# A change to a kernel

A Trainium2 kernel in raw Bass. Each change is traced through the code before it is run; then its result is given, and at the end why.

## The inputs

From the reference program:

~~~python
kernel_name = 'mk_conv_seq_d4_conv_nhwc256_r2_38a86e'
~~~

The reference program's inputs, by name, type and shape:

~~~text
x: float32 [64, 32, 32, 128]
L0_conv_w1: float32 [256, 256]
L0_conv_b1: float32 [256]
L0_conv_w2: float32 [256]
L0_conv_b2: float32 []
L0_conv_w_y: float32 [128]
L1_conv_Wq: float32 [128, 16]
L1_conv_bq: float32 [16]
L1_conv_Wk: float32 [128, 16]
L1_conv_bk: float32 [16]
L1_conv_Wv: float32 [128, 128]
L1_conv_bv: float32 [128]
L1_conv_gamma: float32 []
L2_conv_wq: float32 [128, 16]
L2_conv_bq: float32 [16]
L2_conv_wk: float32 [128, 16]
L2_conv_bk: float32 [16]
L2_conv_wv: float32 [128, 128]
L2_conv_bv: float32 [128]
L3_conv_w1: float32 [256, 256]
L3_conv_b1: float32 [256]
L3_conv_w2: float32 [256]
L3_conv_b2: float32 []
L3_conv_w_y: float32 [128]
~~~

## The kernel

This version passes the check below. Parts that the changes do not touch are left out, as marked.

~~~python
import math
from contextlib import ExitStack
import numpy as np
import concourse.bass as bass
from concourse import mybir
F32 = mybir.dt.float32
F32R = mybir.dt.float32r
ALU = mybir.AluOpType
ACT = mybir.ActivationFunctionType
AX_X = mybir.AxisListType.X
P = 128
SIDE = 32
CELLS = SIDE * SIDE
BATCH = 64
HID = 256
DQK = 16
BANK = 512
def spiral_path():
    cy = cx = SIDE // 2
    path, seen = [], set()
    def visit(ring, y, x):
        if 0 <= y < SIDE and 0 <= x < SIDE and (y, x) not in seen:
            seen.add((y, x))
            path.append((ring, y, x))
# ... lines 25 to 36 left out
LATE, OLD, NEW, STEP, EDGE = range(5)
def neighbours(y, x):
    near = ((y - 1, x), (y + 1, x), (y, x - 1), (y, x + 1))
    return [(a, b) for a, b in near if 0 <= a < SIDE and 0 <= b < SIDE]
def levels_of_cells():
    path = spiral_path()
    rank = {(y, x): n for n, (_, y, x) in enumerate(path)}
    level, ring = {}, {}
    for n, (r, y, x) in enumerate(path):
        earlier = [level[c] for c in neighbours(y, x) if rank[c] < n]
        level[y, x] = max(earlier, default=-1 if (y, x) != (0, 0) else 0) + 1
        ring[y, x] = r
    ending = {path[n][1:] for n in range(1, CELLS) if n + 1 == CELLS or path[n + 1][0] != path[n][0]}
    order = sorted(level, key=lambda c: (c in ending, level[c], ring[c]))
    return rank, level, ending, order
RANK, LEVEL, ENDING_CELLS, ORDER = levels_of_cells()
LEVELS = max(LEVEL.values()) + 1
STARTS = [sum(LEVEL[c] < lv and c not in ENDING_CELLS for c in ORDER) for lv in range(LEVELS + 1)]
OWN_LEVEL = [LEVEL[c] for c in ORDER]
CHUNK = 96
TAIL = 114
WINDOW = 452
def chunk_levels():
    first = [0, 2, 6, 8]
    for lv in range(8, TAIL):
        if STARTS[lv + 1] - STARTS[first[-1]] > CHUNK and lv > first[-1]:
            first.append(lv)
    return first + [TAIL]
CHUNKS = chunk_levels()
ENDING = len(CHUNKS) - 1
def chunk_cells(k):
    return slice(STARTS[TAIL], CELLS) if k == ENDING else slice(STARTS[CHUNKS[k]], STARTS[CHUNKS[k + 1]])
def chunk_size(k):
    return chunk_cells(k).stop - chunk_cells(k).start
# ... lines 71 to 79 left out
PLACES, ARENA = chunk_places()
PLACE = [k * CELLS + n for k in range(ENDING + 1) for n in range(chunk_size(k))]
def chunk_of_images(k, base, first, images):
    n = chunk_size(k)
    return slice(base + first * n, base + (first + images) * n)
def earlier_tenants(k):
    mine = range(PLACES[k], PLACES[k] + chunk_size(k))
    return [e for e in range(1, k) if k < ENDING and set(mine) & set(range(PLACES[e], PLACES[e] + chunk_size(e)))]
def wavefront():
    at = {c: PLACE[n] for n, c in enumerate(ORDER)}
# ... lines 90 to 135 left out
GRID, ENDS, SUMS_LATE, SUMS_OLD, SUMS_NEW, STEPS, EDGES, FIRST_READ, LAST_READ = wavefront()
def level_size(lv):
    return STARTS[lv + 1] - STARTS[lv] + (ENDS[lv] is not None)
def positive(engine, semaphore, value):
    if not isinstance(value, int) or value > 0:
        engine.wait_ge(semaphore, value)
IMAGES = 32
GROUPS = BATCH // IMAGES
HALVES = HID // P
WIDE = max(level_size(lv) for lv in range(LEVELS))
NC = ENDING + 1
LAYERS = 2
JOBS = LAYERS * BATCH
MT = CELLS // P
UNITS = 2 * MT
DEEP = 4
PROBS = 4
ROW_GROUP = P // 2
ROW_GROUPS = [slice(0, ROW_GROUP), slice(ROW_GROUP, P)]
COPIES = 3
LOW_COPY = {"q": 0, "k": 1}
TOP_ROW = 54
LN2 = math.log(2.0)
JOIN = 64
WEIGHED = 36
A, B, BOTH = range(3)
STREAMS = (A, B, BOTH)
SPAN = {A: range(JOIN), B: range(JOIN), BOTH: range(JOIN, LEVELS)}
PICTURES = {A: slice(0, IMAGES), B: slice(IMAGES, BATCH), BOTH: slice(0, BATCH)}
def count(c):
    return PICTURES[c].stop - PICTURES[c].start
def wait_loaded(engine, n, g, k, loaded, refilled, last_filled):
    if n == 0 or k not in FIRST_LOADS:
        engine.wait_ge(loaded[g][k], 16 * (n + 1))
    else:
        engine.wait_ge(refilled[g], 16 * len(FIRST_LOADS) * (IMAGES - (g == B)))
        if g == B:
            engine.wait_ge(last_filled, len(FIRST_LOADS))
def levels_done(n, c, lv):
    return n * len(SPAN[c]) + lv + 1 - SPAN[c].start
def late_count(n, c, lv):
    per = [len(SUMS_LATE[v]) for v in SPAN[c]]
    return n * sum(per) + sum(per[:lv - SPAN[c].start])
def step_turns(c, lv):
    return len(STEPS[lv]) * (2 if (c, lv) == (BOTH, JOIN) else 1)
def turn_count(n, c, lv):
    per = [len(SUMS_OLD[v]) + len(SUMS_NEW[v]) + len(EDGES[v]) + (step_turns(c, v) if v > WEIGHED else 0)
           for v in SPAN[c]]
    return n * sum(per) + sum(per[:lv - SPAN[c].start])
def streams_at(lv):
    return (A, B) if lv < JOIN else (BOTH,)
def own_parts(lv):
    n = STARTS[lv + 1] - STARTS[lv]
    return [(0, n, PLACE[STARTS[lv]])] * (n > 0) + ([(n, 1, ENDS[lv])] if ENDS[lv] is not None else [])
def columns(t, c, lv, o=0, k=None):
    n, b = level_size(lv), count(c)
    return t[:, 0:b * n].rearrange("p (b n) -> p b n", b=b)[:, :, o:o + (n if k is None else k)]
def cells(t, c, lv):
    return t[:, PICTURES[c], 0:level_size(lv)]
def first_chunks(lv, first_use):
    return [k for k in range(NC) if min(first_use[chunk_cells(k)]) == lv]
FIRST_LOADS = sorted((k for k in range(NC) if not earlier_tenants(k)),
                     key=lambda k: (min(FIRST_READ[chunk_cells(k)]), -chunk_size(k) if k else -CELLS))
KEPT = sum(chunk_size(k) for k in FIRST_LOADS if k != ENDING)
OPEN = STARTS[CHUNKS[ENDING - 1]]
def is_job(i):
    return 0 <= i < JOBS
def job_layer(i):
    return i // IMAGES % LAYERS
def job_image(i):
    return i // (LAYERS * IMAGES) * IMAGES + i % IMAGES
def half(h):
    return slice(h * BANK, (h + 1) * BANK)
def tile(m):
    return slice(m * P, (m + 1) * P)
def queries_at(g, h):
    return h if g == 0 else 1 - h
def network(nc, ctx, t):
    sb = lambda name, shape, dt=F32: ctx.enter_context(nc.sbuf_tensor(name, shape, dt))
    sem = lambda name: ctx.enter_context(nc.semaphore(name))
    psum = [ctx.enter_context(nc.psum_tensor(f"psum{n}", [P, CELLS], F32)) for n in range(4)]
    inner = [nc.dram_tensor(f"layer{n}_out", [BATCH, P, CELLS], F32, kind="Internal").ap() for n in range(3)]
    scan_weights = [[t[f"L{n}_conv_{w}"] for w in ("w1", "b1", "w2", "b2", "w_y")] for n in (0, 3)]
    heads = [[t[f"L1_conv_{w}"] for w in ("Wq", "bq", "Wk", "bk", "Wv", "bv")],
             [t[f"L2_conv_{w}"] for w in ("wq", "bq", "wk", "bk", "wv", "bv")]]
    shift_row = [nc.dram_tensor(f"shift_row{n}", [2, CELLS], F32, kind="Internal").ap() for n in range(2)]
    arena = sb("arena", [P, BATCH * ARENA])
    def chunk_block(k):
        return arena[:, chunk_of_images(k, BATCH * PLACES[k], 0, BATCH)].rearrange("p (b n) -> p b n", b=BATCH)
    def spot(c, place, w):
        k, n = divmod(place, CELLS)
        return chunk_block(k)[:, PICTURES[c], n:n + w]
    shared = [sb(f"shared{n}", [P, BATCH * WIDE]) for n in range(4)]
    near = [shared[n][:].rearrange("p (b n) -> p b n", b=BATCH) for n in range(2)]
    hidden = [shared[2 + h][:].rearrange("p (b n) -> p b n", b=BATCH) for h in range(HALVES)]
    w1_own = [sb(f"w1_own{n}", [P, HID]) for n in range(2)]
    w1_sum = [sb(f"w1_sum{n}", [P, HID]) for n in range(2)]
    b1_col = [sb(f"b1_col{n}", [P, HALVES]) for n in range(2)]
    w2_col = [sb(f"w2_col{n}", [P, HALVES]) for n in range(2)]
    w2wy = [[sb(f"w2wy{n}_{h}", [P, P]) for h in range(HALVES)] for n in range(2)]
    w2_ratio = [sb(f"w2_ratio{n}", [P, 1]) for n in range(2)]
    signs, choice = sb("signs", [P, HALVES]), sb("choice", [P, 4 + HALVES])
    wy_col = [sb(f"wy_col{n}", [P, 1]) for n in range(2)]
    b2wy = [sb(f"b2wy{n}", [P, 1]) for n in range(2)]
    x = [sb(f"x{n}", [P, CELLS]) for n in range(DEEP)]
    q = [sb(f"q{n}", [P, CELLS], F32R) for n in range(3)]
    k = [sb(f"k{n}", [P, BANK], F32R) for n in range(DEEP)]
    v = [shared[n][:, half(0)] for n in range(2)]
    v_high = [sb(f"v_high{n}", [P, BANK], F32R) for n in range(2)]
    v_low = [sb(f"v_low{n}", [P, BANK], F32R) for n in range(2)]
    probs_high = [sb(f"probs_high{n}", [P, BANK], F32R) for n in range(2)]
    probs_low = [sb(f"probs_low{n}", [P, BANK], F32R) for n in range(2)]
    probs = [shared[2 + n // 2][:, half(n % 2)] for n in range(PROBS)]
    top = [sb(f"top{n}", [P, MT]) for n in range(2)]
    total = [sb(f"total{n}", [P, MT]) for n in range(2)]
    guess = [sb(f"guess{n}", [P, MT]) for n in range(2)]
    shrink = [sb(f"shrink{n}", [P, MT]) for n in range(2)]
    ratio, excess, square, slope, log_sum = (sb(n, [P, MT]) for n in ("ratio", "excess", "square", "slope", "log_sum"))
    shift = [sb(f"shift{n}", [P, 2 * MT], F32R) for n in range(2)]
    turned = [sb(f"turned{n}", [2 * MT, P]) for n in range(2)]
    wq_rows = [sb(f"wq_rows{n}", [P, ROW_GROUP]) for n in range(LAYERS)]
# ... lines 257 to 268 left out
    mix_ps, misc_ps = psum[2][:, half(0)], psum[2][:, half(1)]
    def pre(c, lv, h):
        return psum[c if c != BOTH else 3 * (1 - lv % 2)][:, half(h)]
    def step(c, lv):
        return psum[2][:, half(c)] if c != BOTH else psum[1][:, half(lv % 2)]
# ... lines 274 to 282 left out
    weighed = [sem(f"weighed{c}") for c in (A, B)]
    heads_cleared, ident_filled, heads_in, heads_ready = (sem(n) for n in
                                                          ("heads_cleared", "ident_filled", "heads_in", "heads_ready"))
    x_in = [sem(f"x_in{n}") for n in range(DEEP)]
    out_stored = [sem(f"out_stored{n}") for n in range(DEEP)]
    k_raw, k_high, k_ready = sem("k_raw"), sem("k_high"), sem("k_ready")
    q_raw, q_high, q_ready = sem("q_raw"), sem("q_high"), sem("q_ready")
    v_raw, v_ready, v_rounded = sem("v_raw"), sem("v_ready"), sem("v_rounded")
    probs_rounded, probs_split = sem("probs_rounded"), sem("probs_split")
    rows_ready, row_max, row_summed = sem("rows_ready"), sem("row_max"), sem("row_summed")
    guess_ready, shrink_ready, log_turn, shift_ready = (sem(n) for n in
                                                        ("guess_ready", "shrink_ready", "log_turn", "shift_ready"))
    q_swapped, shift_stored, shift_placed = ([sem(f"{name}{n}") for n in range(2)]
                                             for name in ("q_swapped", "shift_stored", "shift_placed"))
    shift_rows, shift_turned = sem("shift_rows"), sem("shift_turned")
    keys_ready, probs_ready, mixed, out_ready = (sem(n) for n in ("keys_ready", "probs_ready", "mixed", "out_ready"))
    block = ctx.enter_context(nc.Block())
    HEADS_CLEARED = 4 * LAYERS + 2
    HEADS_IN = 16 * ((3 + 3 + 6 + 6 + 2) * LAYERS + 1)
    HEADS_READY = 18
    LOG_TURNS = 11
    @block.sync
    def _(sp):
        def wait_level(g, n, lv):
            c = g if lv < JOIN else BOTH
            sp.wait_ge(updated[c], levels_done(n, c, lv))
# ... lines 309 to 343 left out
        def load_first_images():
            for k in range(ENDING - 1):
                sp.wait_ge(stored[A][k], 16)
            sp.wait_ge(scan_weights_ready, 2 * (2 + HALVES))
            for i in range(DEEP):
                sp.dma_start(x[i][:, 0:OPEN], inner[0][i, :, 0:OPEN]).then_inc(x_in[i], 16)
# ... lines 350 to 371 left out
        def store_image(i):
            if is_job(i):
                sp.wait_ge(out_ready, 2 * i + 2)
                sp.dma_start(inner[job_layer(i) + 1][job_image(i), :, :], x[i % DEEP][:]
                             ).then_inc(out_stored[i % DEEP], 16)
        def swap_queries(i):
            if is_job(i):
                sp.wait_ge(q_ready, i + 1)
                for g in range(2):
                    sp.dma_start(q[i % 3][ROW_GROUPS[g], half(1)].bitcast(F32),
                                 q[i % 3][ROW_GROUPS[1 - g], half(0)].bitcast(F32)).then_inc(q_swapped[i % 2], 16)
        def store_shift(i):
            if is_job(i):
# ... lines 385 to 405 left out
        with nc.allow_non_contiguous_dma(reason="small weight columns"):
# ... lines 407 to 425 left out
            for b in range(DEEP):
                sp.wait_ge(out_stored[b], 16 * (JOBS // DEEP))
            follow(1)
            for g in range(GROUPS):
# ... lines 430 to 432 left out
    def _(pool):
        for n in range(LAYERS):
            nc.gpsimd.memset(wq_rows[n][:], 0.0).then_inc(heads_cleared, 1)
            nc.gpsimd.memset(wk_rows[n][:], 0.0).then_inc(heads_cleared, 1)
            nc.gpsimd.memset(bq_rows[n][:], 0.0).then_inc(heads_cleared, 1)
            nc.gpsimd.memset(bk_rows[n][:], 0.0).then_inc(heads_cleared, 1)
        nc.gpsimd.memset(ident[:], 0.0).then_inc(heads_cleared, 1)
        pool.wait_ge(heads_cleared, 4 * LAYERS + 1)
        nc.gpsimd.affine_select(out=ident[:], in_=ident[:], compare_op=ALU.not_equal, fill=1.0,
                                base=0, pattern=[[-1, P]], channel_multiplier=1).then_inc(heads_cleared, 1)
        def late_sums(n, c, lv):
            for g in (A, B) if c == BOTH else (c,):
                for k in first_chunks(lv, FIRST_READ):
                    wait_loaded(pool, n, g, k, loaded, refilled, last_filled)
            if lv >= 2:
                for e in STREAMS if c == BOTH else (c,):
                    if lv - 2 in SPAN[e]:
                        pool.wait_ge(pre_ready[e], levels_done(n, e, lv - 2) * HALVES)
            turn = late_count(n, c, lv)
            for o, w, s0, s1 in SUMS_LATE[lv]:
                out = near[lv % 2][:, PICTURES[c], o:o + w]
                if s0 is None:
                    pool.wait_ge(late_ready[c], turn)
                in0 = out if s0 is None else spot(c, s0, w)
                nc.gpsimd.tensor_tensor(out, in0, spot(c, s1, w), ALU.add
                                        ).then_inc(late_ready[c], 1)
                turn += 1
        def split_probs(i, u):
            if is_job(i):
                n = UNITS // 2 * i + u // 2
                pool.wait_ge(probs_rounded, n + 1)
                nc.gpsimd.tensor_tensor(probs_low[n % 2][:], probs[u % PROBS], probs_high[n % 2][:], ALU.subtract
                                        ).then_inc(probs_split, 1)
        def log_sums(i):
            if not is_job(i):
                return
            turn = LOG_TURNS * i
            pool.wait_ge(shrink_ready, i + 1)
            nc.gpsimd.tensor_tensor(ratio[:], shrink[i % 2][:], total[i % 2][:], ALU.mult).then_inc(log_turn, 1)
            pool.wait_ge(log_turn, turn + 1)
            nc.gpsimd.tensor_scalar(excess[:], ratio[:], -1.0, None, ALU.add).then_inc(log_turn, 1)
            nc.gpsimd.tensor_tensor(log_sum[:], top[i % 2][:], guess[i % 2][:], ALU.subtract).then_inc(log_turn, 1)
            pool.wait_ge(log_turn, turn + 3)
            nc.gpsimd.tensor_tensor(square[:], excess[:], excess[:], ALU.mult).then_inc(log_turn, 1)
            nc.gpsimd.tensor_scalar(slope[:], excess[:], -0.25, 1.0 / 3.0, ALU.mult, ALU.add).then_inc(log_turn, 1)
            pool.wait_ge(log_turn, turn + 5)
            nc.gpsimd.tensor_tensor(slope[:], slope[:], excess[:], ALU.mult).then_inc(log_turn, 1)
        def shift_values(i):
            if not is_job(i):
                return
            turn = LOG_TURNS * i + 6
            high, low = shift[i % 2][:, 0:MT], shift[i % 2][:, MT:2 * MT]
            pool.wait_ge(log_turn, turn)
            nc.gpsimd.tensor_scalar(slope[:], slope[:], -0.5, None, ALU.add).then_inc(log_turn, 1)
            nc.gpsimd.tensor_tensor(log_sum[:], log_sum[:], excess[:], ALU.subtract).then_inc(log_turn, 1)
            pool.wait_ge(log_turn, turn + 2)
            nc.gpsimd.tensor_tensor(slope[:], slope[:], square[:], ALU.mult).then_inc(log_turn, 1)
            pool.wait_ge(log_turn, turn + 3)
            nc.gpsimd.tensor_tensor(ratio[:], log_sum[:], slope[:], ALU.subtract).then_inc(log_turn, 1)
            pool.wait_ge(log_turn, turn + 4)
            positive(pool, shift_rows, i - 1)
            nc.gpsimd.tensor_copy(high, ratio[:]).then_inc(log_turn, 1)
            pool.wait_ge(log_turn, turn + 5)
            nc.gpsimd.tensor_tensor(low, ratio[:], high, ALU.subtract).then_inc(shift_ready, 1)
        def scan(n):
            for lv in range(LEVELS):
                for c in streams_at(lv):
                    late_sums(n, c, lv)
        scan(0)
        for j in range(-3, JOBS + 1):
            for s in range(MT):
                split_probs(j, 2 * s + 1)
                if s == 2:
                    log_sums(j + 1)
                if s == 3:
                    shift_values(j + 1)
        pool.wait_ge(mixed, UNITS * JOBS)
        scan(1)
    @block.vector
    def _(dve):
        def larger_first(n):
            turn = n * 36
            rows = x[DEEP - 1][:, n * HID:(n + 1) * HID]
            part = [x[DEEP - 2][:, tile(m)] for m in range(6)]
            negated = x[DEEP - 2][:, 0:HID]
            nc.vector.tensor_scalar(negated, rows, -1.0, None, ALU.mult).then_inc(weights_turn, 1)
# ... lines 519 to 523 left out
            dve.wait_ge(weights_turn, turn + 2)
            nc.vector.tensor_tensor(part[0], rows[:, tile(1)], rows[:, tile(0)], ALU.is_gt).then_inc(weights_turn, 1)
            nc.vector.tensor_tensor(choice[:, 0:1], signs[:, 1:2], signs[:, 0:1], ALU.is_gt).then_inc(weights_turn, 1)
            dve.wait_ge(weights_turn, turn + 4)
            nc.vector.tensor_scalar(part[1], part[0], -1.0, 1.0, ALU.mult, ALU.add).then_inc(weights_turn, 1)
            nc.vector.tensor_scalar(choice[:, 1:2], choice[:, 0:1], -1.0, 1.0, ALU.mult, ALU.add
                                    ).then_inc(weights_turn, 1)
            turn += 6
            for w in (w1_own[n], w1_sum[n]):
                dve.wait_ge(weights_turn, turn)
                first, second = w[:, tile(0)], w[:, tile(1)]
                nc.vector.tensor_tensor(part[2], first, part[1], ALU.mult).then_inc(weights_turn, 1)
                nc.vector.tensor_tensor(part[3], second, part[0], ALU.mult).then_inc(weights_turn, 1)
                nc.vector.tensor_tensor(part[4], first, part[0], ALU.mult).then_inc(weights_turn, 1)
                nc.vector.tensor_tensor(part[5], second, part[1], ALU.mult).then_inc(weights_turn, 1)
                dve.wait_ge(weights_turn, turn + 4)
                nc.vector.tensor_tensor(first, part[2], part[3], ALU.add).then_inc(weights_turn, 1)
                nc.vector.tensor_tensor(second, part[4], part[5], ALU.add).then_inc(weights_turn, 1)
                turn += 6
            dve.wait_ge(weights_turn, turn)
# ... lines 544 to 565 left out
        def prepare_scan(n):
            dve.wait_ge(scan_weights_in[n], 16 * 9)
            larger_first(n)
            nc.vector.tensor_tensor(b2wy[n][:], b2wy[n][:], wy_col[n][:], ALU.mult).then_inc(scan_weights_ready, 1)
            for h in range(HALVES):
                nc.vector.tensor_scalar(w2wy[n][h][:], w2wy[n][h][:], w2_col[n][:, h:h + 1], None,
                                        ALU.mult).then_inc(scan_weights_ready, 1)
            dve.wait_ge(scan_weights_ready, (n + 1) * (2 + HALVES))
        def prepare_heads():
            dve.wait_ge(heads_in, HEADS_IN)
            nc.vector.tensor_copy(ident_r[:], ident[:]).then_inc(heads_ready, 1)
            nc.vector.tensor_tensor(bv_col[0][:], bv_col[0][:], gamma_col[:], ALU.mult).then_inc(heads_ready, 1)
            nc.vector.tensor_scalar(wv_sb[0][:], wv_sb[0][:], gamma_col[:], None, ALU.mult).then_inc(heads_ready, 1)
            turn = 3
            for a, g in LOW_COPY.items():
                first = slice(DQK * g, DQK * (g + 1))
                second = slice(ROW_GROUP + DQK * g, ROW_GROUP + DQK * (g + 1))
                nc.vector.tensor_reduce(low_rows[a][:], ident[:, first], AX_X, ALU.add).then_inc(heads_ready, 1)
                nc.vector.tensor_reduce(other_rows[:], ident[:, second], AX_X, ALU.add).then_inc(heads_ready, 1)
                turn += 2
                dve.wait_ge(heads_ready, turn)
                nc.vector.tensor_tensor(low_rows[a][:], low_rows[a][:], other_rows[:], ALU.add
                                        ).then_inc(heads_ready, 1)
                turn += 1
                dve.wait_ge(heads_ready, turn)
            nc.vector.tensor_reduce(top_ones[:], ident[:, TOP_ROW:TOP_ROW + 2], AX_X, ALU.add
                                    ).then_inc(heads_ready, 1)
            nc.vector.tensor_reduce(other_rows[:], ident[:, ROW_GROUP + TOP_ROW:ROW_GROUP + TOP_ROW + 2], AX_X,
                                    ALU.add).then_inc(heads_ready, 1)
            turn += 2
            dve.wait_ge(heads_ready, turn)
            nc.vector.tensor_tensor(top_ones[:], top_ones[:], other_rows[:], ALU.add).then_inc(heads_ready, 1)
            turn += 1
            dve.wait_ge(heads_ready, turn)
            for n in range(LAYERS):
                nc.vector.tensor_tensor(low_bias["k"][n][:], low_rows["k"][:], bk_rows[n][:], ALU.mult
                                        ).then_inc(heads_ready, 1)
                nc.vector.tensor_tensor(low_bias["q"][n][:], low_rows["q"][:], bq_rows[n][:], ALU.mult
                                        ).then_inc(heads_ready, 1)
                turn += 2
                dve.wait_ge(heads_ready, turn)
                nc.vector.tensor_tensor(bk_rows[n][:], bk_rows[n][:], top_ones[:], ALU.add).then_inc(heads_ready, 1)
                turn += 1
            dve.wait_ge(heads_ready, HEADS_READY)
# ... lines 610 to 645 left out
        def sums(n, c, lv):
            old_sums(n, c, lv)
            new_sums(n, c, lv)
        def weigh(n, c, lv):
            dve.wait_ge(tanh_ready[c], levels_done(n, c, lv) * HALVES)
            nc.vector.scalar_tensor_tensor(cells(hidden[0], c, lv), cells(hidden[1], c, lv), w2_ratio[n][:],
                                           cells(hidden[0], c, lv), ALU.mult, ALU.add).then_inc(weighed[c], 1)
# ... lines 653 to 674 left out
        def scan(n):
            weigh(n, A, 0)
            for c in (A, B):
                old_sums(n, c, 1)
            for lv in range(WEIGHED):
                for c in (A, B):
                    update(n, c, lv)
                    new_sums(n, c, lv + 1)
                    if c == A:
                        weigh(n, B, lv)
                    elif lv + 1 < WEIGHED:
                        weigh(n, A, lv + 1)
                    if lv + 2 <= WEIGHED:
                        old_sums(n, c, lv + 2)
                    else:
                        sums(n, c, lv + 2)
                if (n, lv) == (0, 20):
                    prepare_scan(1)
            for lv in range(WEIGHED, JOIN - 1):
                for c in (A, B):
                    add_steps(n, c, lv + 1)
                    update(n, c, lv)
                    if lv + 2 < JOIN:
                        sums(n, c, lv + 2)
            sums(n, BOTH, JOIN)
            add_steps(n, BOTH, JOIN)
            for c in (A, B):
                update(n, c, JOIN - 1)
            for lv in range(JOIN, LEVELS):
                if lv + 1 < LEVELS:
                    sums(n, BOTH, lv + 1)
                    add_steps(n, BOTH, lv + 1)
                update(n, BOTH, lv)
        def row_maximum(i, m):
            if is_job(i):
                if m == 0:
                    positive(dve, shift_ready, i - 1)
                dve.wait_ge(rows_ready, MT * i + m + 1)
                nc.vector.reduce_max(top[i % 2][:, m:m + 1], rows_ps[m % 2][:], AX_X, negate=True
                                     ).then_inc(row_max, 1)
        def split_keys(i):
            if is_job(i):
                n = job_layer(i)
                dve.wait_ge(k_raw, i + 1)
                nc.vector.tensor_scalar(k[i % DEEP][:], misc_ps, low_rows["k"][:], low_bias["k"][n][:], ALU.mult, ALU.add
                                        ).then_inc(k_high, 1)
                dve.wait_ge(k_high, i + 1)
                nc.vector.scalar_tensor_tensor(k[i % DEEP][:], misc_ps, bk_rows[n][:], k[i % DEEP][:],
                                               ALU.add, ALU.subtract).then_inc(k_ready, 1)
        def split_queries(i):
            if is_job(i):
                n = job_layer(i)
                dve.wait_ge(q_raw, i + 1)
                nc.vector.tensor_scalar(q[i % 3][:, half(0)], misc_ps, low_rows["q"][:], low_bias["q"][n][:],
                                        ALU.mult, ALU.add).then_inc(q_high, 1)
                dve.wait_ge(q_high, i + 1)
                nc.vector.scalar_tensor_tensor(q[i % 3][:, half(0)], misc_ps, bq_rows[n][:], q[i % 3][:, half(0)],
                                               ALU.add, ALU.subtract).then_inc(q_ready, 1)
        def take_shift(i):
            if is_job(i):
                dve.wait_ge(shift_rows, i + 1)
                positive(dve, shift_stored[i % 2], 16 * (i // 2))
                nc.vector.tensor_copy(turned[i % 2][:], misc_ps[0:2 * MT, 0:P]).then_inc(shift_turned, 1)
        def round_probs(i, u):
            if is_job(i):
                n = UNITS // 2 * i + u // 2
                dve.wait_ge(probs_ready, UNITS * i + u + 1)
                positive(dve, mixed, 2 * (n - 2) + 2)
                nc.vector.tensor_copy(probs_high[n % 2][:], probs[u % PROBS]).then_inc(probs_rounded, 1)
        def low_values(i):
            if is_job(i):
                dve.wait_ge(v_rounded, i + 1)
                nc.vector.tensor_tensor(v_low[i % 2][:], misc_ps, v_high[i % 2][:], ALU.subtract
                                        ).then_inc(v_ready, 1)
        def guess_log(i):
            if is_job(i):
                dve.wait_ge(row_summed, MT * (i + 1))
                nc.vector.tensor_scalar(guess[i % 2][:], total[i % 2][:].bitcast(mybir.dt.int32), LN2 / 2.0**23,
                                        -(127.0 - 0.043) * LN2, ALU.mult, ALU.add).then_inc(guess_ready, 1)
        def output(i, h):
            if is_job(i):
                dve.wait_ge(mixed, UNITS * i + MT * (h + 1))
                nc.vector.scalar_tensor_tensor(x[i % DEEP][:, half(h)], mix_ps, bv_col[job_layer(i)][:],
                                               x[i % DEEP][:, half(h)], ALU.add, ALU.add).then_inc(out_ready, 1)
        def attention(j, s):
            if s == 1:
                output(j - 1, 1)
            if s == 5:
                output(j, 0)
            row_maximum(j + 1 + (s + 6) // MT, (s + 6) % MT)
            if s == 2:
                guess_log(j + 1)
            if s == 3:
                low_values(j + 1)
            if s == 5:
                take_shift(j + 1)
            if s == 6:
                split_keys(j + 3)
            if s == 7:
                split_queries(j + 3)
            round_probs(j, 2 * s + 1)
        prepare_scan(0)
        scan(0)
        prepare_heads()
        for j in range(-3, JOBS + 1):
            for s in range(MT):
                attention(j, s)
        dve.wait_ge(mixed, UNITS * JOBS)
        scan(1)
    @block.scalar
    def _(act):
        def squash(n, c, lv):
            for h in range(HALVES):
                act.wait_ge(pre_ready[c], (levels_done(n, c, lv) - 1) * HALVES + h + 1)
                nc.scalar.activation(cells(hidden[h], c, lv), columns(pre(c, lv, h), c, lv), ACT.Tanh,
                                     bias=b1_col[n][:, h:h + 1]).then_inc(tanh_ready[c], 1)
        def exponentials(i, u):
            if is_job(i):
                act.wait_ge(keys_ready, UNITS * i + u + 1)
                if u % 2 == 0:
                    positive(act, mixed, UNITS * i + u - PROBS + 1)
                else:
                    positive(act, probs_split, UNITS // 2 * i + u // 2 - PROBS // 2 + 1)
                nc.scalar.activation(probs[u % PROBS], keys_ps[u % 2], ACT.Exp).then_inc(probs_ready, 1)
        def row_sums(i, m):
            if is_job(i):
                act.wait_ge(row_max, MT * i + m + 1)
                nc.scalar.activation(rows_ps[m % 2][:], rows_ps[m % 2][:], ACT.Exp, bias=top[i % 2][:, m:m + 1],
                                     accum_out=total[i % 2][:, m:m + 1]).then_inc(row_summed, 1)
        def values(i, h):
            if is_job(i):
                act.wait_ge(v_raw, 2 * i + h + 1)
                if h == 0:
                    nc.scalar.activation(v[i % 2], misc_ps, ACT.Copy).then_inc(v_ready, 1)
                else:
                    nc.scalar.activation(v_high[i % 2][:], misc_ps, ACT.Copy).then_inc(v_rounded, 1)
        def shrink_sums(i):
            if is_job(i):
                act.wait_ge(guess_ready, i + 1)
                nc.scalar.activation(shrink[i % 2][:], guess[i % 2][:], ACT.Exp, scale=-1.0).then_inc(shrink_ready, 1)
        def attention(j, s):
            row_sums(j + 1 + (s + 5) // MT, (s + 5) % MT)
            exponentials(j, 2 * s)
            exponentials(j, 2 * s + 1)
            if s == 2:
                shrink_sums(j + 1)
            if s in (1, 3):
                values(j + 1, s // 2)
        def load_scan_weights(n):
            w1, b1, w2, b2, w_y = scan_weights[n]
            act.dma_start(w1_own[n][:], w1[0:P, :]).then_inc(scan_weights_in[n], 16)
            act.dma_start(w1_sum[n][:], w1[P:2 * P, :]).then_inc(scan_weights_in[n], 16)
            with nc.allow_non_contiguous_dma(reason="small weight columns"):
                act.dma_start(b1_col[n][:], b1.rearrange("(h p) -> p h", p=P)).then_inc(scan_weights_in[n], 16)
                act.dma_start(w2_col[n][:], w2.rearrange("(h p) -> p h", p=P)).then_inc(scan_weights_in[n], 16)
                for h in range(HALVES):
                    act.dma_start(w2wy[n][h][:], w_y.rearrange("(a c) -> a c", a=1).to_broadcast([P, P])
                                  ).then_inc(scan_weights_in[n], 16)
                act.dma_start(wy_col[n][:], w_y.rearrange("(c a) -> c a", a=1)).then_inc(scan_weights_in[n], 16)
                act.dma_start(b2wy[n][:], b2.to_broadcast([P, 1])).then_inc(scan_weights_in[n], 16)
        def load_weight_rows(n):
            act.dma_start(x[DEEP - 1][:, n * HID:(n + 1) * HID], scan_weights[n][2].rearrange("(a c) -> a c", a=1).to_broadcast([P, HID])
                          ).then_inc(scan_weights_in[n], 16)
        def fill_first_images():
            for i in range(DEEP):
                for k in (ENDING - 1, ENDING):
                    nc.scalar.activation(x[i][:, chunk_cells(k)], chunk_block(k)[:, i, :], ACT.Copy
                                         ).then_inc(x_tail, 1)
        def fill_last_picture():
            i = JOBS - 1
            act.wait_ge(out_ready, 2 * i + 1)
            for k in sorted(FIRST_LOADS):
                if k == ENDING:
                    act.wait_ge(out_ready, 2 * i + 2)
                nc.scalar.activation(chunk_block(k)[:, job_image(i), :], x[i % DEEP][:, chunk_cells(k)], ACT.Copy
                                     ).then_inc(last_filled, 1)
        with nc.allow_non_contiguous_dma(reason="rows to all partitions"):
# ... lines 852 to 854 left out
            load_weight_rows(1)
        act.wait_ge(weights_turn, 26)
        for lv in range(LEVELS):
            for c in streams_at(lv):
                squash(0, c, lv)
        act.wait_ge(updated[BOTH], len(SPAN[BOTH]))
        fill_first_images()
        act.wait_ge(heads_in, HEADS_IN)
        act.wait_ge(scan_weights_in[1], 16 * 9)
        for j in range(-3, JOBS + 1):
            for s in range(MT):
                attention(j, s)
        fill_last_picture()
        act.wait_ge(mixed, UNITS * JOBS)
        for lv in range(LEVELS):
            for c in streams_at(lv):
                squash(1, c, lv)
    @block.tensor
    def _(pe):
        def own_products(n, c, lv):
            for g in (A, B) if c == BOTH else (c,):
                for k in first_chunks(lv, OWN_LEVEL):
                    wait_loaded(pe, n, g, k, loaded, refilled, last_filled)
            for h in range(HALVES):
                for m, (o, w, place) in enumerate(own_parts(lv)):
                    nc.tensor.matmul(columns(pre(c, lv, h), c, lv, o, w), w1_own[n][:, tile(h)],
                                     spot(c, place, w), start=(m == 0), stop=False,
                                     skip_group_check=True)
        def near_products(n, c, lv):
# ... lines 884 to 891 left out
        def steps(n, c, lv):
# ... lines 893 to 899 left out
            for h in range(HALVES):
                pe.wait_ge(tanh_ready[c], (levels_done(n, c, lv) - 1) * HALVES + h + 1)
                mm = nc.tensor.matmul(columns(step(c, lv), c, lv), w2wy[n][h][:], cells(hidden[h], c, lv),
                                      start=(h == 0), stop=(h == HALVES - 1))
            mm.then_inc(step_ready[c], 1)
        def scan(n):
            own_products(n, A, 0)
            pe.wait_ge(scan_weights_ready, n * (2 + HALVES) + 1)
            near_products(n, A, 0)
            own_products(n, B, 0)
            pe.wait_ge(scan_weights_ready, (n + 1) * (2 + HALVES))
            for lv in range(WEIGHED):
                steps(n, A, lv)
                near_products(n, B, lv)
                own_products(n, A, lv + 1)
                steps(n, B, lv)
                near_products(n, A, lv + 1)
                own_products(n, B, lv + 1)
            near_products(n, B, WEIGHED)
            for lv in range(WEIGHED, JOIN):
                for c in (A, B):
                    steps(n, c, lv)
                    if lv + 1 < JOIN:
                        own_products(n, c, lv + 1)
                        near_products(n, c, lv + 1)
            own_products(n, BOTH, JOIN)
            for lv in range(JOIN, LEVELS):
                near_products(n, BOTH, lv)
                steps(n, BOTH, lv)
                if lv + 1 < LEVELS:
                    own_products(n, BOTH, lv + 1)
        def key_energies(i, u):
# ... lines 932 to 938 left out
            nc.tensor.matmul(keys_ps[g], k[i % DEEP][ROW_GROUPS[g], tile(m)],
                             q[i % 3][ROW_GROUPS[g], half(queries_at(g, h))], start=True, stop=True).then_inc(keys_ready, 1)
        def row_energies(i, m):
            if not is_job(i):
                return
            if m == 0:
                pe.wait_ge(k_ready, i + 1)
                pe.wait_ge(q_ready, i + 1)
                pe.wait_ge(q_swapped[i % 2], 32 * (i // 2 + 1))
            positive(pe, row_summed, MT * i + m - 1)
            h, r = m // (MT // 2), m % (MT // 2)
            for g in range(2):
                mm = nc.tensor.matmul(rows_ps[m % 2][:, half(g)],
                                      q[i % 3][ROW_GROUPS[g], tile(queries_at(g, h) * MT // 2 + r)],
                                      k[i % DEEP][ROW_GROUPS[g], :], start=True, stop=True)
            mm.then_inc(rows_ready, 1)
        def mix(i, u):
            if not is_job(i):
                return
            h, m = u // MT, u % MT
            if u == 0:
                pe.wait_ge(v_ready, 2 * i + 2)
            if m == 0:
                positive(pe, out_ready, 2 * i + h)
            t = tile(m // 2)
            if m % 2 == 0:
                pe.wait_ge(probs_ready, UNITS * i + u + 1)
                nc.tensor.matmul(mix_ps, v[i % 2][:, t], probs[u % PROBS], start=(m == 0), stop=False
                                 ).then_inc(mixed, 1)
            else:
                n = UNITS // 2 * i + u // 2
                pe.wait_ge(probs_rounded, n + 1)
                nc.tensor.matmul(mix_ps, v_high[i % 2][:, t], probs_high[n % 2][:], start=False, stop=False)
                nc.tensor.matmul(mix_ps, v_low[i % 2][:, t], probs_high[n % 2][:], start=False, stop=False)
                pe.wait_ge(probs_split, n + 1)
                nc.tensor.matmul(mix_ps, v_high[i % 2][:, t], probs_low[n % 2][:], start=False, stop=(m == MT - 1)
                                 ).then_inc(mixed, 1)
        def project_keys(i):
            if not is_job(i):
                return
            pe.wait_ge(x_in[i % DEEP], 16 * (i // DEEP + 1))
            if i < DEEP:
                pe.wait_ge(x_tail, 2 * (i + 1))
            positive(pe, q_ready, i)
            positive(pe, shift_turned, i - 1)
            for g in range(2):
                mm = nc.tensor.matmul(misc_ps[ROW_GROUPS[g], :], wk_rows[job_layer(i)][:], x[i % DEEP][:, half(g)],
                                      start=True, stop=True)
            mm.then_inc(k_raw, 1)
        def project_queries(i):
            if not is_job(i):
                return
            pe.wait_ge(k_ready, i + 1)
            for g in range(2):
                mm = nc.tensor.matmul(misc_ps[ROW_GROUPS[g], :], wq_rows[job_layer(i)][:], x[i % DEEP][:, half(g)],
                                      start=True, stop=True)
            mm.then_inc(q_raw, 1)
        def project_values(i, h):
            if not is_job(i):
                return
            if h == 0:
                pe.wait_ge(q_ready, min(i + 2, JOBS))
            else:
                pe.wait_ge(v_ready, 2 * i + 1)
            for m in range(MT // 2):
                mm = nc.tensor.matmul(misc_ps[:, tile(m)], x[i % DEEP][:, tile(h * MT // 2 + m)],
                                      wv_sb[job_layer(i)][:], start=True, stop=True)
            mm.then_inc(v_raw, 1)
        def turn_shift(i):
            if not is_job(i):
                return
            pe.wait_ge(shift_ready, i + 1)
            pe.wait_ge(v_ready, 2 * i + 2)
            nc.tensor.matmul(misc_ps[0:2 * MT, 0:P], shift[i % 2][:], ident_r[:], start=True, stop=True
                             ).then_inc(shift_rows, 1)
        def attention(j, s):
            key_energies(j, 2 * s)
            key_energies(j, 2 * s + 1)
            row_energies(j + 1 + (s + 6) // MT, (s + 6) % MT)
            if s in (1, 3):
                project_values(j + 1, s // 2)
            if s == 5:
                turn_shift(j + 1)
            if s == 6:
                project_keys(j + 3)
            if s == 7:
                project_queries(j + 3)
            for u in (2 * s - 2, 2 * s - 1):
                mix(j + u // UNITS, u % UNITS)
        pe.wait_ge(weights_turn, 14)
        scan(0)
        pe.wait_ge(heads_ready, HEADS_READY)
        pe.wait_ge(updated[BOTH], len(SPAN[BOTH]))
        for j in range(-3, JOBS + 1):
            for s in range(MT):
                attention(j, s)
        pe.wait_ge(scan_weights_ready, 2 * (2 + HALVES))
        pe.wait_ge(out_ready, 2 * JOBS)
        scan(1)
def build(nc, t):
    with ExitStack() as ctx:
        network(nc, ctx, t)
def kernel(**inputs):
# ... lines 1042 to 1050 left out
    t = {n: nc.dram_tensor(n, a.shape, F32, kind="ExternalInput").ap() for n, a in arrays.items()}
    t["y_cells"] = nc.dram_tensor("y_cells", [P, BATCH * CELLS], F32, kind="ExternalOutput").ap()
# ... lines 1053 to 1056 left out
        part = got[:, chunk_of_images(k, BATCH * chunk_cells(k).start, 0, BATCH)]
# ... lines 1058 to 1060 left out
~~~

## The check

Each version is built for the chip and then run in the instruction-level simulator with its race detector on. The run must end, and the outputs must be finite and agree with the reference within bounds. A version can fail by a data race, a semaphore race, a deadlock, NaN or inf, wrong values, a read of memory that it has not written, or a refusal by the build. The simulator fills memory that was never written with NaN and refuses most reads of bytes that still belong to an earlier tile.

## Change 1, to the kernel above

~~~diff
--- before.py
+++ after.py
@@ -53,9 +53,9 @@
 LEVELS = max(LEVEL.values()) + 1
 STARTS = [sum(LEVEL[c] < lv and c not in ENDING_CELLS for c in ORDER) for lv in range(LEVELS + 1)]
 OWN_LEVEL = [LEVEL[c] for c in ORDER]
-CHUNK = 96
+CHUNK = 80
 TAIL = 114
-WINDOW = 452
+WINDOW = 400
 def chunk_levels():
     first = [0, 2, 6, 8]
     for lv in range(8, TAIL):
@@ -148,6 +148,7 @@
 JOBS = LAYERS * BATCH
 MT = CELLS // P
 UNITS = 2 * MT
+SPLITS = UNITS * 3 // 4
 DEEP = 4
 PROBS = 4
 ROW_GROUP = P // 2
@@ -208,6 +209,16 @@
     return slice(h * BANK, (h + 1) * BANK)
 def tile(m):
     return slice(m * P, (m + 1) * P)
+def in_passes(u):
+    return u % 4 != 3
+def split_count(i, u):
+    return SPLITS * i + 3 * (u // 4) + u % 4
+WHOLE_TILES = [5, 7]
+SPLIT_TILES = [0, 4, 1, 2, 6, 3]
+SPLIT_PART = [slice(0, 2 * P), slice(2 * P, 6 * P)]
+RAW_PART = [slice(2 * P, 4 * P), slice(0, 4 * P)]
+def value_tiles(h):
+    return WHOLE_TILES + SPLIT_TILES[:2] if h == 0 else SPLIT_TILES[2:]
 def queries_at(g, h):
     return h if g == 0 else 1 - h
 def network(nc, ctx, t):
@@ -240,11 +251,11 @@
     x = [sb(f"x{n}", [P, CELLS]) for n in range(DEEP)]
     q = [sb(f"q{n}", [P, CELLS], F32R) for n in range(3)]
     k = [sb(f"k{n}", [P, BANK], F32R) for n in range(DEEP)]
-    v = [shared[n][:, half(0)] for n in range(2)]
-    v_high = [sb(f"v_high{n}", [P, BANK], F32R) for n in range(2)]
-    v_low = [sb(f"v_low{n}", [P, BANK], F32R) for n in range(2)]
-    probs_high = [sb(f"probs_high{n}", [P, BANK], F32R) for n in range(2)]
-    probs_low = [sb(f"probs_low{n}", [P, BANK], F32R) for n in range(2)]
+    v = [shared[n][:, 0:P * len(WHOLE_TILES)] for n in range(2)]
+    v_high = [sb(f"v_high{n}", [P, P * len(SPLIT_TILES)], F32R) for n in range(2)]
+    v_low = [sb(f"v_low{n}", [P, P * len(SPLIT_TILES)], F32R) for n in range(2)]
+    probs_high = [sb(f"probs_high{n}", [P, BANK], F32R) for n in range(PROBS)]
+    probs_low = [sb(f"probs_low{n}", [P, BANK], F32R) for n in range(PROBS)]
     probs = [shared[2 + n // 2][:, half(n % 2)] for n in range(PROBS)]
     top = [sb(f"top{n}", [P, MT]) for n in range(2)]
     total = [sb(f"total{n}", [P, MT]) for n in range(2)]
@@ -296,6 +307,7 @@
                                              for name in ("q_swapped", "shift_stored", "shift_placed"))
     shift_rows, shift_turned = sem("shift_rows"), sem("shift_turned")
     keys_ready, probs_ready, mixed, out_ready = (sem(n) for n in ("keys_ready", "probs_ready", "mixed", "out_ready"))
+    whole_mixed = sem("whole_mixed")
     block = ctx.enter_context(nc.Block())
     HEADS_CLEARED = 4 * LAYERS + 2
     HEADS_IN = 16 * ((3 + 3 + 6 + 6 + 2) * LAYERS + 1)
@@ -459,9 +471,9 @@
                 turn += 1
         def split_probs(i, u):
             if is_job(i):
-                n = UNITS // 2 * i + u // 2
+                n = split_count(i, u)
                 pool.wait_ge(probs_rounded, n + 1)
-                nc.gpsimd.tensor_tensor(probs_low[n % 2][:], probs[u % PROBS], probs_high[n % 2][:], ALU.subtract
+                nc.gpsimd.tensor_tensor(probs_low[n % PROBS][:], probs[u % PROBS], probs_high[n % PROBS][:], ALU.subtract
                                         ).then_inc(probs_split, 1)
         def log_sums(i):
             if not is_job(i):
@@ -501,12 +513,14 @@
         scan(0)
         for j in range(-3, JOBS + 1):
             for s in range(MT):
-                split_probs(j, 2 * s + 1)
+                for u in (2 * s, 2 * s + 1):
+                    if in_passes(u):
+                        split_probs(j, u)
                 if s == 2:
                     log_sums(j + 1)
                 if s == 3:
                     shift_values(j + 1)
-        pool.wait_ge(mixed, UNITS * JOBS)
+        pool.wait_ge(mixed, SPLITS * JOBS)
         scan(1)
     @block.vector
     def _(dve):
@@ -737,14 +751,15 @@
                 nc.vector.tensor_copy(turned[i % 2][:], misc_ps[0:2 * MT, 0:P]).then_inc(shift_turned, 1)
         def round_probs(i, u):
             if is_job(i):
-                n = UNITS // 2 * i + u // 2
+                n = split_count(i, u)
                 dve.wait_ge(probs_ready, UNITS * i + u + 1)
-                positive(dve, mixed, 2 * (n - 2) + 2)
-                nc.vector.tensor_copy(probs_high[n % 2][:], probs[u % PROBS]).then_inc(probs_rounded, 1)
-        def low_values(i):
-            if is_job(i):
-                dve.wait_ge(v_rounded, i + 1)
-                nc.vector.tensor_tensor(v_low[i % 2][:], misc_ps, v_high[i % 2][:], ALU.subtract
+                positive(dve, mixed, n - PROBS + 1)
+                nc.vector.tensor_copy(probs_high[n % PROBS][:], probs[u % PROBS]).then_inc(probs_rounded, 1)
+        def low_values(i, h):
+            if is_job(i):
+                dve.wait_ge(v_rounded, 2 * i + h + 1)
+                part, raw = SPLIT_PART[h], RAW_PART[h]
+                nc.vector.tensor_tensor(v_low[i % 2][:, part], misc_ps[:, raw], v_high[i % 2][:, part], ALU.subtract
                                         ).then_inc(v_ready, 1)
         def guess_log(i):
             if is_job(i):
@@ -753,7 +768,7 @@
                                         -(127.0 - 0.043) * LN2, ALU.mult, ALU.add).then_inc(guess_ready, 1)
         def output(i, h):
             if is_job(i):
-                dve.wait_ge(mixed, UNITS * i + MT * (h + 1))
+                dve.wait_ge(mixed, SPLITS * i + SPLITS // 2 * (h + 1))
                 nc.vector.scalar_tensor_tensor(x[i % DEEP][:, half(h)], mix_ps, bv_col[job_layer(i)][:],
                                                x[i % DEEP][:, half(h)], ALU.add, ALU.add).then_inc(out_ready, 1)
         def attention(j, s):
@@ -761,25 +776,27 @@
                 output(j - 1, 1)
             if s == 5:
                 output(j, 0)
+            if s in (2, 4):
+                low_values(j + 1, s // 4)
             row_maximum(j + 1 + (s + 6) // MT, (s + 6) % MT)
             if s == 2:
                 guess_log(j + 1)
-            if s == 3:
-                low_values(j + 1)
             if s == 5:
                 take_shift(j + 1)
             if s == 6:
                 split_keys(j + 3)
             if s == 7:
                 split_queries(j + 3)
-            round_probs(j, 2 * s + 1)
+            for u in (2 * s, 2 * s + 1):
+                if in_passes(u):
+                    round_probs(j, u)
         prepare_scan(0)
         scan(0)
         prepare_heads()
         for j in range(-3, JOBS + 1):
             for s in range(MT):
                 attention(j, s)
-        dve.wait_ge(mixed, UNITS * JOBS)
+        dve.wait_ge(mixed, SPLITS * JOBS)
         scan(1)
     @block.scalar
     def _(act):
@@ -791,10 +808,10 @@
         def exponentials(i, u):
             if is_job(i):
                 act.wait_ge(keys_ready, UNITS * i + u + 1)
-                if u % 2 == 0:
-                    positive(act, mixed, UNITS * i + u - PROBS + 1)
+                if in_passes(u):
+                    positive(act, probs_split, split_count(i, u) - 2)
                 else:
-                    positive(act, probs_split, UNITS // 2 * i + u // 2 - PROBS // 2 + 1)
+                    positive(act, whole_mixed, UNITS // 4 * i + u // 4)
                 nc.scalar.activation(probs[u % PROBS], keys_ps[u % 2], ACT.Exp).then_inc(probs_ready, 1)
         def row_sums(i, m):
             if is_job(i):
@@ -805,9 +822,9 @@
             if is_job(i):
                 act.wait_ge(v_raw, 2 * i + h + 1)
                 if h == 0:
-                    nc.scalar.activation(v[i % 2], misc_ps, ACT.Copy).then_inc(v_ready, 1)
-                else:
-                    nc.scalar.activation(v_high[i % 2][:], misc_ps, ACT.Copy).then_inc(v_rounded, 1)
+                    nc.scalar.activation(v[i % 2], misc_ps[:, 0:P * len(WHOLE_TILES)], ACT.Copy).then_inc(v_ready, 1)
+                nc.scalar.activation(v_high[i % 2][:, SPLIT_PART[h]], misc_ps[:, RAW_PART[h]], ACT.Copy
+                                     ).then_inc(v_rounded, 1)
         def shrink_sums(i):
             if is_job(i):
                 act.wait_ge(guess_ready, i + 1)
@@ -865,7 +882,7 @@
             for s in range(MT):
                 attention(j, s)
         fill_last_picture()
-        act.wait_ge(mixed, UNITS * JOBS)
+        act.wait_ge(mixed, SPLITS * JOBS)
         for lv in range(LEVELS):
             for c in streams_at(lv):
                 squash(1, c, lv)
@@ -952,27 +969,31 @@
                                       q[i % 3][ROW_GROUPS[g], tile(queries_at(g, h) * MT // 2 + r)],
                                       k[i % DEEP][ROW_GROUPS[g], :], start=True, stop=True)
             mm.then_inc(rows_ready, 1)
-        def mix(i, u):
-            if not is_job(i):
-                return
-            h, m = u // MT, u % MT
-            if u == 0:
-                pe.wait_ge(v_ready, 2 * i + 2)
-            if m == 0:
-                positive(pe, out_ready, 2 * i + h)
-            t = tile(m // 2)
-            if m % 2 == 0:
+        def split_rows(u):
+            return tile(3 * (u % MT // 4) + u % 4)
+        def mix_high(i, u):
+            if is_job(i):
+                n = split_count(i, u)
+                if u == 0:
+                    pe.wait_ge(v_ready, 3 * i + 3)
+                if u % MT == 0:
+                    positive(pe, out_ready, 2 * i + u // MT)
+                pe.wait_ge(probs_rounded, n + 1)
+                nc.tensor.matmul(mix_ps, v_high[i % 2][:, split_rows(u)], probs_high[n % PROBS][:],
+                                 start=(u % MT == 0), stop=False)
+                nc.tensor.matmul(mix_ps, v_low[i % 2][:, split_rows(u)], probs_high[n % PROBS][:],
+                                 start=False, stop=False)
+        def mix_low(i, u):
+            if is_job(i):
+                n = split_count(i, u)
+                pe.wait_ge(probs_split, n + 1)
+                nc.tensor.matmul(mix_ps, v_high[i % 2][:, split_rows(u)], probs_low[n % PROBS][:],
+                                 start=False, stop=(u % MT == MT - 2)).then_inc(mixed, 1)
+        def mix_whole(i, u):
+            if is_job(i):
                 pe.wait_ge(probs_ready, UNITS * i + u + 1)
-                nc.tensor.matmul(mix_ps, v[i % 2][:, t], probs[u % PROBS], start=(m == 0), stop=False
-                                 ).then_inc(mixed, 1)
-            else:
-                n = UNITS // 2 * i + u // 2
-                pe.wait_ge(probs_rounded, n + 1)
-                nc.tensor.matmul(mix_ps, v_high[i % 2][:, t], probs_high[n % 2][:], start=False, stop=False)
-                nc.tensor.matmul(mix_ps, v_low[i % 2][:, t], probs_high[n % 2][:], start=False, stop=False)
-                pe.wait_ge(probs_split, n + 1)
-                nc.tensor.matmul(mix_ps, v_high[i % 2][:, t], probs_low[n % 2][:], start=False, stop=(m == MT - 1)
-                                 ).then_inc(mixed, 1)
+                nc.tensor.matmul(mix_ps, v[i % 2][:, tile(u % MT // 4)], probs[u % PROBS], start=False, stop=False
+                                 ).then_inc(whole_mixed, 1)
         def project_keys(i):
             if not is_job(i):
                 return
@@ -999,16 +1020,16 @@
             if h == 0:
                 pe.wait_ge(q_ready, min(i + 2, JOBS))
             else:
-                pe.wait_ge(v_ready, 2 * i + 1)
-            for m in range(MT // 2):
-                mm = nc.tensor.matmul(misc_ps[:, tile(m)], x[i % DEEP][:, tile(h * MT // 2 + m)],
+                pe.wait_ge(v_ready, 3 * i + 2)
+            for m, at in enumerate(value_tiles(h)):
+                mm = nc.tensor.matmul(misc_ps[:, tile(m)], x[i % DEEP][:, tile(at)],
                                       wv_sb[job_layer(i)][:], start=True, stop=True)
             mm.then_inc(v_raw, 1)
         def turn_shift(i):
             if not is_job(i):
                 return
             pe.wait_ge(shift_ready, i + 1)
-            pe.wait_ge(v_ready, 2 * i + 2)
+            pe.wait_ge(v_ready, 3 * i + 3)
             nc.tensor.matmul(misc_ps[0:2 * MT, 0:P], shift[i % 2][:], ident_r[:], start=True, stop=True
                              ).then_inc(shift_rows, 1)
         def attention(j, s):
@@ -1023,8 +1044,16 @@
                 project_keys(j + 3)
             if s == 7:
                 project_queries(j + 3)
-            for u in (2 * s - 2, 2 * s - 1):
-                mix(j + u // UNITS, u % UNITS)
+            i, u = j + (2 * s - 2) // UNITS, (2 * s - 2) % UNITS
+            if s % 2 == 1:
+                mix_high(i, u)
+                mix_high(i, u + 1)
+                mix_low(i, u)
+            else:
+                mix_whole(i, u + 1)
+                mix_low(i, u - 1)
+                mix_high(i, u)
+                mix_low(i, u)
         pe.wait_ge(weights_turn, 14)
         scan(0)
         pe.wait_ge(heads_ready, HEADS_READY)
~~~

### Trace

1. Hunks in order.
- `CHUNK` 96→80, `WINDOW` 452→400: chunk bounds, `PLACES`, `ARENA`, size of `arena`.
- `SPLITS` = 12; helpers `in_passes`, `split_count`, tile lists, `SPLIT_PART`, `RAW_PART`.
- `v` 256 columns; `v_high`/`v_low` 768 columns; `probs_high`/`probs_low` four slots each.
- New semaphore `whole_mixed`.
- Pool: `split_probs` for three of four units; final wait `mixed` ≥ 12·JOBS.
- DVE: `round_probs`, `low_values(i, h)` at s=2,4, `output` counts.
- ACT: `exponentials` waits; `values` adds a `v_high` copy at h=0.
- PE: `mix` becomes `mix_high`/`mix_low`/`mix_whole` into `mix_ps`; `project_values` tile order; `v_ready` counts 3 per job.

2. Space. `v_high`/`v_low` grow 4×1024 B; probs slots grow 4×2048 B; total +12288 B per partition. If `ARENA` follows `WINDOW`, 52 columns × 64 × 4 B = 13312 B are freed. `chunk_places` is left out, so the total cannot be formed.

3. Value layout against the passing code. There, even m uses `v` (x tiles 0..3) at `tile(m // 2)`, odd m uses `v_high` (x tiles 4..7). So unit m meets x tile m//2 + 4·(m%2): m=0..7 → 0,4,1,5,2,6,3,7. This fits `key_energies` using `g` as parity (its head is left out and unchanged).
New whole units: m=3,7 → tiles 5,7 = `WHOLE_TILES`, read at `tile(u % MT // 4)` = 0,1. Split units m=0,1,2,4,5,6 → tiles 0,4,1,2,6,3 = `SPLIT_TILES`; `split_rows` gives 0,1,2,3,4,5.
h=0 projects [5,7,0,4]: columns 0:256 to `v`, 256:512 to `v_high[:, 0:256]`. h=1 projects [1,2,6,3]: columns 0:512 to `v_high[:, 256:768]`. The mapping agrees and all 768 columns are written.

4. PE mix order for job i. s=1: high0, high1, low0. s=2 (u=2): whole3, low1, high2, low2. s=3: high4, high5, low4. s=4: whole7, low5, high6, low6. s=5..7 and the next s=0 (i=j−1, u=14: whole15, low13, high14, low14) repeat this for the second half. `start` is on high0 and high8, first of each half; `stop` on low6 and low14, last. `mixed` increments in order n = 0,1,2,…,11. `output` h=0 waits 12i+6 (low6, n=5); h=1 waits 12i+12. The Trainium skill (TensorE: Matmul & The Clock Gate) states matmuls start and end in program order, so whole7 is complete when low6 signals. `high8` waits `out_ready` ≥ 2i+1 before restarting the bank. Counts match, final 1536.

5. `probs_high[n % 4]` and `probs_low[n % 4]` reuse. Is slot n overwritten while PE reads n−4? `positive(dve, mixed, n - PROBS + 1)`: for n=4 waits `mixed` ≥ 1, low0, which follows high0. Pool's previous read of `probs_high[0]` precedes low0 through `probs_split`. Pool's write of `probs_low[n%4]` waits `probs_rounded` ≥ n+1, after that DVE wait. For n=12 (next job, u=0): waits 9, low of n=8. Closed through the chain.

6. `probs[u % 4]` reuse by ACT. Split u: previous tenant u−4 has count n−3; wait `probs_split` ≥ n−2 is its split, which itself waited for the DVE rounding. u=4: n=3, waits 1 (split of u=0). Whole u=7: `whole_mixed` ≥ 4i+1, whole3; u=3 of job 1: ≥ 4, whole15 of job 0. The u%4 class is the same for both tenants, so no tenant changes kind.

7. `misc_ps` bank, h=0. PE s=1 projects, `v_raw` 2i+1. ACT copies `v` (`v_ready` +1), then `v_high` (`v_rounded` 2i+1), reading disjoint columns on one engine. DVE `low_values(i,0)` waits `v_rounded` ≥ 2i+1 and reads `misc_ps[:, 256:512]`. The Trainium skill (PSUM — Partial Sum Buffer) forbids two engines on one bank at once even for reads. ACT's first copy is earlier in a strict FIFO queue, and the DVE read follows the second copy's completion; the two copies carry different semaphores, so the order for the first rests on that FIFO. DVE takes one PSUM input only.

8. `v_ready` has two incrementers. Can 3i+2 be met by a wrong pair? Per job: ACT copy, DVE low h0, DVE low h1. Low h1 needs `v_rounded` 2i+2, which needs `v_raw` 2i+2, which needs PE past `v_ready` ≥ 3i+2. So only ACT's copy and low h0 can give 3i+2; both readers are done before h=1 overwrites the bank. 3i+3 needs all three; job i+1's copy needs PE past `turn_shift(i)`, which waits 3i+3. Unambiguous.

9. `misc_ps` next writers. `turn_shift(j+1)` at s=5 waits 3i+3, after low h1 (DVE s=4). `project_keys` waits `shift_turned`, unchanged. `project_values(.,0)` waits `q_ready`, unchanged.

10. `v`, `v_high`, `v_low` `[i % 2]` overwrite for job i=j+1 starts at s=1 of round j. Last readers: job j−1's whole15 and low14 at PE (j, s=0). ACT's wait `v_raw` ≥ 2i+1 comes from a matmul at PE (j, s=1), later in program order. DVE's `v_low` write follows through `v_rounded`. Previously `v_high` was written at h=1 only; the earlier write is still behind those readers.

11. Deadlock, round j by s.
- DVE `round_probs` waits on `mixed`: s=2 u=5 (n=4) needs low0 (PE s=1); s=3 u=6 needs low1 (PE s=2); s=4 u=8,9 need low2 (s=2), low4 (s=3); s=5 u=10 needs low5 (s=4); s=6 needs low6, low8 (s=4,5); s=7 needs low9 (s=6); next s=0 needs low10, low12 (s=6,7); s=1 needs low13 (s=0); s=2 u=4 needs low14 (s=0). Each is an earlier PE step, and PE mixes at step s need DVE and Pool of step s−1 only.
- ACT step s: u=4,5 (s=2) need splits of u=0,1 (Pool s=0); u=6 needs Pool s=1; u=7 needs whole3 (PE s=2), which needs exp3 (ACT s=1).
- DVE s=2 `low_values` needs ACT s=1 `values`, needing PE s=1 projection. PE s=3 projection waits DVE s=2's first instruction. DVE s=4 low needs ACT s=3 `values`, after exp6, exp7 and PE s=3. PE s=5 `turn_shift` needs DVE s=4 and Pool s=3.
- Pool s=2: splits 4,5 (DVE s=2 end), then `log_sums` (ACT s=2 `shrink_sums`, DVE s=2 `guess_log`). ACT s=2 exponentials precede `shrink_sums` and, of Pool, need only s=0.
- DVE s=5 `output(j,0)` needs low6 (PE s=4); PE s=5 high8 waits it after `row_energies`, which needs ACT s=4 `row_sums`.
- First rounds j=−3..−1: job 0 values at j=−1; last round j=128 runs s=0 mixes of job 127 and `output(127,1)`.
No cycle appears.

12. Transition to `scan(1)`, where `shared` is reused: Pool, DVE and ACT wait `mixed` ≥ 1536, low14 of job 127, after whole15's reads of `v` and `probs`, and after the last split. `fill_last_picture` waits are unchanged.

13. Precision. More units use high/low float32r passes with the low×low term dropped; operand dtypes per matmul (F32R with F32R, F32 with F32) are consistent. The dropped term is second order.

14. `CHUNK`/`WINDOW`: chunks, `FIRST_LOADS` and `earlier_tenants` are derived; `load`, `store`, `refill`, `wavefront` are left out and cannot be traced.

15. Forecast. No certain fault is found in the printed lines. The riskiest new access is the extra ACT and DVE read of `misc_ps` at h=0 before PE rewrites it, closed by `pe.wait_ge(v_ready, 3 * i + 2)` and `dve.wait_ge(v_rounded, 2 * i + h + 1)`. Remaining risk lies in SBUF space and the smaller arena window. The version is expected to pass.

Verdict before the run: it passes the check (chance of passing: 77 in 100).

### Result

The version passed the check. It also gave the right result on a Trainium2 chip.

## Why change 1 passed

A near version failed with a data race:

~~~text
PsumBankConflict: PSUM bank conflict (core 0): DVE READ(psum2) and the earlier Activation READ(psum2) both use PSUM bank 5, partitions 0-31, and nothing orders them: the earlier instruction is Activation instruction #407 and engine DVE is only synchronized with Activation instructions through #406.
Prior Instruction I-27765 : ACT Activation out=[dt.float32@shared0_set:[[1024, 128], [1, 256]]] in=[dt.float32@psum2_set+512:[[1024, 128], [1, 256]], 0, 1, 0] func=ActivationFunctionType.Copy  update:S[v_ready]++1
[cut]
~~~

From that version to this one:

~~~diff
--- before.py
+++ after.py
@@ -822,8 +822,8 @@
             if is_job(i):
                 act.wait_ge(v_raw, 2 * i + h + 1)
+                if h == 0:
+                    nc.scalar.activation(v[i % 2], misc_ps[:, 0:P * len(WHOLE_TILES)], ACT.Copy).then_inc(v_ready, 1)
                 nc.scalar.activation(v_high[i % 2][:, SPLIT_PART[h]], misc_ps[:, RAW_PART[h]], ACT.Copy
                                      ).then_inc(v_rounded, 1)
-                if h == 0:
-                    nc.scalar.activation(v[i % 2], misc_ps[:, 0:P * len(WHOLE_TILES)], ACT.Copy).then_inc(v_ready, 1)
         def shrink_sums(i):
             if is_job(i):
~~~

The easiest place to break was the `misc_ps` bank at h=0. ScalarE now reads it twice, and VectorE's `low_values` reads `misc_ps[:, raw]` after only `dve.wait_ge(v_rounded, 2 * i + h + 1)`.

The deciding rule comes from the Trainium skill (PSUM — Partial Sum Buffer): two engines on one bank and quadrant collide, read against read and at disjoint columns too, so PSUM is guarded by bank, not by address.

In `values` the copy into `v[i % 2]` stands first, and the copy into `v_high`, which increments `v_rounded`, stands last. The ScalarE queue is strict FIFO, so VectorE's one wait covers both reads.

The near version had the two swapped. `v_rounded` came from instruction #406, and the `v` copy (I-27765, into `shared0`, 256 columns at `psum2_set+512`, `v_ready`++1) ran as #407. The message says DVE is synchronized only through #406 and that both reads use bank 5, the second half of `psum[2]`, which is `misc_ps`. The DVE read is likely `low_values` at h=0; its line is cut. ScalarE read columns 0:256 and VectorE 256:512, so no byte was shared. Message and skill page agree.

The near version on a chip: not run.

The trace in hindsight. Step 7 decided it: it applied the bank rule to reads and rested the `v` copy on its place before the `v_rounded` copy, the order the near version reversed. Step 8 closed PE's rewrite through `v_ready` ≥ 3i+2. Step 15 named both waits but not the order of the two copies, without which the `v_rounded` wait covers one read only.

One clause of step 11 is false: "PE mixes at step s need DVE and Pool of step s−1 only". `high0` at s=1 and `high8` at s=5 wait for `out_ready`, which `output` raises in DVE's same step, as step 11 itself says later for `high8`; `mix_whole` waits for ScalarE's `probs_ready`. The conclusion holds, since `output` is DVE's first instruction of that step and needs only PE's mixes of the step before. The other steps hold on a recount.

Steps 2 and 14 rested on the left-out `chunk_places`, `wavefront`, `load`, `store` and `refill`; step 3 took the parity of `g` in `key_energies` as a guess; step 13 judged precision without a bound. The pass and the chip run settle space, chunking, tile mapping and precision for these inputs.

To carry over. When a change gives one engine a second read of a PSUM bank that another engine reads next, check that what the other engine waits for covers the last of those reads, not only an earlier one. Disjoint columns of one bank and quadrant do not make the two engines safe.
